# A change to a kernel

A Trainium2 kernel in raw Bass. Each change is traced through the code before it is run; then its result is given, and at the end why.

## The inputs

From the reference program:

~~~python
kernel_name = 'mk_gnn_resnorm_d2_gnn_r64_5ae1d5'
~~~

The reference program's inputs, by name, type and shape:

~~~text
x: float32 [50000, 128]
src: int32 [12500]
dst: int32 [12500]
edge_attr_128: float32 [12500, 128]
L0_gnn_W1: float32 [8, 128, 64]
L0_gnn_a1: float32 [8, 128]
L0_gnn_W2: float32 [512, 128]
L0_gnn_a2: float32 [256]
L1_gnn_W1: float32 [128, 256]
L1_gnn_b1: float32 [256]
L1_gnn_W2: float32 [256, 128]
L1_gnn_b2: float32 [128]
L1_gnn_eps: float32 []
~~~

## The kernel

This version passes the check below. Parts that the changes do not touch are left out, as marked.

~~~python
import math
import concourse.bass as bass
from concourse import mybir
from concourse.alu_op_type import AluOpType as ALU
from contextlib import ExitStack
F32 = mybir.dt.float32
BF16 = mybir.dt.bfloat16
I32 = mybir.dt.int32
ACT = mybir.ActivationFunctionType
AX = mybir.AxisListType
ds = bass.ds
def build_gnn(nc, x, src, dst, edge_attr, W1g, a1g, W2g, a2g, W1m, b1m, W2m, b2m, epsm, out):
    N, D = x.shape
    E = src.shape[0]
    P = 125
    T = E // P
    U = 4
    TURNS = T // U
    LO = 256
    HI = -(-N // LO)
    HH = HI // 2
    assert P * T == E and U * TURNS == T and 2 * HH == HI
    HEADS, _, FH = W1g.shape
    C2 = HEADS * FH // 128
    CHUNKS = N // (P * U)
    assert CHUNKS * P * U == N and CHUNKS % 4 == 0 and FH * HEADS == 512
    NONE = float(E)
    ROUND = float(1.5 * 2 ** 23)
    ctx = ExitStack()
    with ctx:
        def sb(name, shape, dt=F32):
            return ctx.enter_context(nc.sbuf_tensor(name, shape, dt))
        def bank(name, shape, dt=F32):
            return ctx.enter_context(nc.psum_tensor(name, shape, dt))
        def sem(name):
            return ctx.enter_context(nc.semaphore(name))
        def dram(name, shape, dt=F32):
            return nc.dram_tensor(name, shape, dt, kind="Internal").ap()
# ... lines 39 to 41 left out
        def carve(when, rows, *shape):
            size = math.prod(shape)
            at = room[when]
            room[when] = at + size
            assert at + size <= T * D
            flat = xs_room[0:rows, at:at + size]
            names = "abcd"[:len(shape)]
            return flat.rearrange(f"p ({' '.join(names)}) -> p {' '.join(names)}", **dict(zip(names, shape))) if len(shape) > 1 else flat
        def early(rows, *shape):
            return carve("early", rows, *shape)
        def late(rows, *shape):
            return carve("late", rows, *shape)
# ... lines 54 to 108 left out
        before = sb("before", [P, U * P])
# ... lines 110 to 119 left out
        SC = 10
# ... lines 121 to 149 left out
        x1_rows = dram("x1_rows", (2 * E, D))
        zero_row_stored = sem("zero_row_stored")
        xin = sb("xin", [P, 4, U, D])
        xex = sb("xex", [P, 4, U, D])
        res = sb("res", [P, 4, U, D])
        hin_t = sb("hin_t", [D, U * P])
        hid = sb("hid", [128, 2, U * P])
        post_sum = sb("post_sum", [P, 2, U, D])
        outb = sb("outb", [P, 4, U, D])
        stats = sb("stats", [P, 4, U, 6])
        moment = sb("moment", [P, 4, U, 2])
        rstd = sb("rstd", [P, 4, U])
        post_stat = sb("post_stat", [P, 4, U, 6])
        post_moment = sb("post_moment", [P, 4, U, 2])
        post_rstd = sb("post_rstd", [P, 4, U])
        x_loaded = [sem(f"x_loaded_{k}") for k in range(4)]
        out_stored = [sem(f"out_stored_{k}") for k in range(4)]
        x_exp = sem("x_exp")
        x_half = sem("x_half")
        x_plus_elu = sem("x_plus_elu")
        x_stats = sem("x_stats")
        x_moments = sem("x_moments")
        x_log = sem("x_log")
        x_rstd = sem("x_rstd")
        x1_ready = sem("x1_ready")
        hin_turned = sem("hin_turned")
        hin_t_ready = sem("hin_t_ready")
        hid_psum = sem("hid_psum")
        hid_ready = sem("hid_ready")
        y_psum = sem("y_psum")
        y_sum = sem("y_sum")
        y_stats = sem("y_stats")
        y_moments = sem("y_moments")
        y_log = sem("y_log")
        y_rstd = sem("y_rstd")
        y_out = sem("y_out")
        key_pad = sb("key_pad", [P, 2, T + 2])
# ... lines 187 to 250 left out
        after = sb("after", [P, T])
# ... lines 252 to 290 left out
        out_free = sem("out_free")
        hot_t_ps = pb[2][:].bitcast(BF16)
        def pipelined(engine, step):
            step(0, 0, 0)
            with engine.Fori(0, TURNS // 2) as pair:
                for half in range(2):
                    step(pair * 2 + (1 + half), 1 - half, pair + half)
        def ahead(engine, first, step):
            first(0, 0, 0)
            with engine.Fori(0, TURNS // 2) as pair:
                for half in range(2):
                    step(pair * 2 + half, 1 - half, pair + half)
            step(TURNS - 1, None, None)
        block = ctx.enter_context(nc.Block())
        @block.sync
        def _(sp):
            sp.dma_start(key_i[:, 0], src.rearrange("(p t) -> p t", t=T)).then_inc(keys_loaded, 16)
            sp.dma_start(key_i[:, 1], dst.rearrange("(p t) -> p t", t=T)).then_inc(keys_loaded, 16)
            sp.wait_ge(consts_ready, 1)
            for tab in meta_src + meta_dst:
                sp.dma_start(tab.rearrange("(p t) c -> p (t c)", p=P), zero[:]).then_inc(meta_zeroed, 16)
            sp.dma_start(w1g[:], W1g.rearrange("h d f -> d h f")).then_inc(weights_loaded, 16)
            sp.dma_start(a1b[:].rearrange("p h f -> p (h f)"), a1g.rearrange("h f -> (h f)").partition_broadcast(D)).then_inc(weights_loaded, 16)
            sp.dma_start(w2g[:, :, 0:D], W2g.rearrange("(c p) f -> p c f", p=128)).then_inc(weights_loaded, 16)
            sp.dma_start(a2b[:], a2g.partition_broadcast(128)).then_inc(weights_loaded, 16)
            sp.dma_start(w1m[:], W1m.rearrange("d (c f) -> d c f", c=2)).then_inc(weights_loaded, 16)
            sp.dma_start(w2m[:], W2m.rearrange("(c p) f -> p c f", p=128)).then_inc(weights_loaded, 16)
            sp.dma_start(b1[:], b1m.rearrange("(c p) -> p c", p=128), allow_slow_non_contiguous=True).then_inc(weights_loaded, 16)
            sp.dma_start(b2[:], b2m.partition_broadcast(3)).then_inc(weights_loaded, 16)
            sp.dma_start(eps1[:], epsm.partition_broadcast(128)).then_inc(weights_loaded, 16)
            sp.wait_ge(consts_ready, 1)
            sp.dma_start(g2[E:E + 1, :], zero[0:1, 0:D + 2]).then_inc(zero_row_stored, 16)
            x_chunks = x.rearrange("(n p u) d -> n p (u d)", p=P, u=U)
            out_chunks = out.rearrange("(n p u) d -> n p (u d)", p=P, u=U)
            def chunk(tensor, n):
                return tensor[ds(n, 1)].rearrange("o p f -> (o p) f")
            for k in range(4):
                sp.dma_start(xin[:, k].rearrange("p u d -> p (u d)"), x_chunks[k]).then_inc(x_loaded[k], 16)
            def node_turn(turn, load):
                for k in range(4):
                    n = turn * 4 + k
                    if load:
                        sp.wait_ge(x_plus_elu, n + 1)
                        sp.dma_start(xin[:, k].rearrange("p u d -> p (u d)"), chunk(x_chunks, n + 4)).then_inc(x_loaded[k], 16)
                    sp.wait_ge(y_out, n + 1)
                    sp.dma_start(chunk(out_chunks, n), outb[:, k].rearrange("p u d -> p (u d)")).then_inc(out_stored[k], 16)
                    sp.wait_ge(out_stored[k], turn * 16 + 16)
                    sp.sem_inc(out_free, 1)
            with sp.Fori(0, CHUNKS // 4 - 1) as turn:
                node_turn(turn, True)
            node_turn(CHUNKS // 4 - 1, False)
            for k, tabs in enumerate((meta_src, meta_dst)):
                for h in range(2):
                    sp.wait_ge(moved[k][h], 16 * T // 2)
            for k, tabs in enumerate((meta_src, meta_dst)):
                for h in range(2):
                    sp.dma_start(meta_in[:, k, h].rearrange("p t c -> p (t c)"),
                                 tabs[h].rearrange("(p t) c -> p (t c)", p=P)).then_inc(meta_loaded, 16)
            def keep_next(turn, k, use):
                sp.wait_ge(x_in[k], use * (32 * U) + 32 * U)
                sp.dma_start(xs_all[:, ds(turn * (U * D), U * D)], xs[:, k].rearrange("p u d -> p (u d)")).then_inc(xs_kept, 16)
                sp.wait_ge(xs_kept, turn * 16 + 16)
                sp.sem_inc(xs_free, 1)
                sp.wait_ge(x1_ready, turn + (CHUNKS + 1))
                sp.dma_start(x1_rows[ds(turn * (U * P) + E, U * P)].rearrange("(u p) d -> p u d", p=P),
                             res[:, 0]).then_inc(pe_x_stored, 16)
            def layer1(turn, k, use):
                if k is not None:
                    keep_next(turn + 1, k, use)
                sp.wait_ge(g2_ready, turn * U + 2 * U)
                sp.dma_start(g2[ds(turn * (U * P), U * P)].rearrange("(u p) d -> p u d", p=P),
                             g2s[:]).then_inc(g2_stored, 16)
                if k is not None:
                    sp.wait_ge(pe_x_stored, turn * 16 + 32)
                    sp.sem_inc(plain_free, 1)
                sp.wait_ge(g2_stored, turn * 16 + 16)
                sp.sem_inc(g2_free, 1)
# ... lines 368 to 371 left out
            def store_x1(turn, k, use):
                sp.wait_ge(x1_ready, turn + (CHUNKS + TURNS + 1))
                sp.dma_start(x1_rows[ds(turn * (U * P), U * P)].rearrange("(u p) d -> p u d", p=P),
                             res[:, 1 + k]).then_inc(x1_stored, 16)
                sp.wait_ge(x1_stored, turn * 16 + 16)
                sp.sem_inc(x1_free, 1)
            pipelined(sp, store_x1)
        @block.gpsimd
        def _(pool):
# ... lines 381 to 408 left out
            gp.iota(edge_no[:], [[1, T]], base=0, channel_multiplier=T,
                   allow_small_or_imprecise_dtypes=True).then_inc(pool_step, 1)
            pool.wait_ge(pool_step, 2)
            gp.tensor_copy(ident16[:], ident[:]).then_inc(consts_ready, 1)
            def split_run(count, w):
                pool.wait_ge(run_cast, count)
                gp.tensor_tensor(run16[:, w, 1], start_tab, run16[:, w, 0], ALU.subtract).then_inc(run_split, 1)
            ahead(pool, lambda turn, w, use: split_run(1, w),
# ... lines 417 to 440 left out
            def get_x(turn, k, first):
                if not first:
                    pool.wait_ge(xt_ready, turn * 2 - 1)
                    pool.sem_inc(pool_go, 1)
                    pool.wait_ge(x_plus_elu, turn + (CHUNKS - 1))
                    pool.sem_inc(pool_go, 1)
                    pool.wait_ge(xs_free, turn)
# ... lines 448 to 466 left out
            def g_slots(turn, k):
                pool.wait_ge(msg_ready, turn + T)
                pool.sem_inc(pool_go, 1)
                gp.tensor_copy(slots_b[:, k], meta_i[:, 0, ds(turn * U, U), 2]).then_inc(bslots_ready, 1)
                pool.wait_ge(bslots_ready, turn + 1)
                pool.sem_inc(pool_go, 1)
            def get_g(k, j):
                gp.indirect_dma_start(
                    out=g[:, k, j], out_offset=None, in_=g2,
                    in_offset=bass.IndirectOffsetOnAxis(ap=slots_b[:, k, j:j + 1], axis=0)).then_inc(g_in[k], 16)
            def out_slots(turn, list_no):
                gp.tensor_copy(slots_c[:], out_row[:, list_no, ds(turn * U, U)]).then_inc(cslots_ready, 1)
                pool.wait_ge(cslots_ready, turn + (TURNS * list_no + 1))
                pool.wait_ge(y_out, turn + (CHUNKS + TURNS * list_no + 1))
                pool.sem_inc(pool_go, 1)
            def put(turn, list_no, k, j, meanwhile):
                gp.indirect_dma_start(
                    out=out, out_offset=bass.IndirectOffsetOnAxis(ap=slots_c[:, j:j + 1], axis=0),
                    in_=outb[:, k, j], in_offset=None, bounds_check=N - 1, oob_is_err=False).then_inc(row_out, 16)
                meanwhile()
                pool.wait_ge(row_out, (turn * U + j) * 16 + (16 * T * list_no + 16))
                pool.sem_inc(row_free, 1)
# ... lines 489 to 492 left out
            for k in range(4):
                pool.wait_ge(out_stored[k], 16 * (CHUNKS // 4))
            with pool.Fori(0, TURNS // 2 - 1) as pair:
                for k in range(2):
# ... lines 497 to 501 left out
            def d_slots(turn, k, first):
                if not first:
                    pool.wait_ge(hin_ready, turn - 1)
                    pool.sem_inc(pool_go, 1)
                gp.tensor_copy(slots_d[:, k], meta_i[:, 1, ds(turn * U, U), 1:4]).then_inc(dslots_ready, 1)
                pool.wait_ge(dslots_ready, turn + 1)
                pool.sem_inc(pool_go, 1)
            def get_d(k, j, what, rows, table, arrived):
                gp.indirect_dma_start(
                    out=rows[:, j], out_offset=None, in_=table,
                    in_offset=bass.IndirectOffsetOnAxis(ap=slots_d[:, k, j, what:what + 1], axis=0)).then_inc(arrived[k], 16)
            def get_ae(k, j):
                get_d(k, j, 0, ra[:, k], x1_rows, ae_in)
                get_d(k, j, 2, ea[:, k], edge_attr, ae_in)
            def get_b(turn, k, first):
                if not first:
                    pool.wait_ge(y_sum, turn + (CHUNKS + TURNS))
                    pool.sem_inc(pool_go, 1)
                for j in range(U):
                    get_d(k, j, 1, res[:, 2 + k], x1_rows, b_in)
# ... lines 522 to 554 left out
        def _(dve):
            v = nc.vector
            def node_sum(n, xv, ex, u):
                flat = "p u d -> p (u d)"
                xv, ex, u = xv.rearrange(flat), ex.rearrange(flat), u.rearrange(flat)
                dve.wait_ge(x_exp, n + 1)
                v.scalar_tensor_tensor(u, ex, 1.0, xv, ALU.min, ALU.add).then_inc(x_half, 1)
                dve.wait_ge(x_half, n + 1)
                v.scalar_tensor_tensor(u, xv, 0.0, u, ALU.max, ALU.add).then_inc(x_plus_elu, 1)
                dve.wait_ge(x_plus_elu, n + 1)
                node_stats(n, u.rearrange("p (u d) -> p u d", d=D), None)
            def node_stats(n, u, k):
                for j in range(U):
                    last = v.bn_stats(stats[:, 0, j], u[:, j])
                last.then_inc(x_stats, 1)
            def node_moments(n, k):
                dve.wait_ge(x_stats, n + 1)
                dve.sem_inc(dve_go, 1)
                for j in range(U):
                    last = v.bn_aggr(moment[:, k, j], stats[:, 0, j])
                last.then_inc(x_moments, 1)
            def node_x1(n, u, k):
                dve.wait_ge(x_rstd, n + 1)
                for j in range(U):
                    last = v.tensor_scalar(u[:, j], u[:, j], moment[:, k, j, 0:1], rstd[:, k, j:j + 1],
                                           ALU.subtract, ALU.mult)
                last.then_inc(x1_ready, 1)
            def result_sum(n, r, k):
                dve.wait_ge(y_psum, n + 1)
                v.tensor_tensor(post_sum[:, k % 2].rearrange("p u d -> p (u d)"), pb[7][0:P, :], r.rearrange("p u d -> p (u d)"), ALU.add).then_inc(y_sum, 1)
                dve.wait_ge(y_sum, n + 2)
                for j in range(U):
                    last = v.bn_stats(post_stat[:, 0, j], post_sum[:, k % 2, j])
                last.then_inc(y_stats, 1)
                dve.wait_ge(y_stats, n + 1)
                dve.sem_inc(dve_go, 1)
                for j in range(U):
                    last = v.bn_aggr(post_moment[:, k, j], post_stat[:, 0, j])
                last.then_inc(y_moments, 1)
            def result(n, k):
                dve.wait_ge(y_rstd, n + 1)
                for j in range(U):
                    last = v.tensor_scalar(outb[:, k, j], post_sum[:, k % 2, j], post_moment[:, k, j, 0:1],
                                           post_rstd[:, k, j:j + 1], ALU.subtract, ALU.mult)
                last.then_inc(y_out, 1)
            dve.wait_ge(keys_loaded, 32)
            v.tensor_scalar(digit_i[:, :, 0], key_i[:], 8, None, ALU.logical_shift_right)
# ... lines 602 to 610 left out
            def one_hots(turn, j, k, w):
                t = turn * U + j
                v.tensor_scalar(hot[:, w, j, k, 0:HI], digits[:, 0:HI], digit[:, k, 0, ds(t, 1)], None, ALU.is_equal)
                return v.tensor_scalar(hot[:, w, j, k, HI:], digits[:], digit[:, k, 1, ds(t, 1)], None, ALU.is_equal)
# ... lines 615 to 652 left out
            def all_hots(turn, w):
                for j in range(U):
                    for k in range(2):
                        last = one_hots(turn, j, k, w)
                last.then_inc(hot_ready, 1)
# ... lines 658 to 692 left out
            dve.wait_ge(found_kept, TURNS + 1)
            def step(ins, n):
                ins.then_inc(bulk_step, 1)
                dve.wait_ge(bulk_step, n)
# ... lines 697 to 723 left out
                v.tensor_reduce(wa[:, k], wa_tmp[:, k], AX.X, ALU.add)
                last = v.tensor_reduce(w2g[:, :, D + k], w2_tmp[:, k], AX.X, ALU.add)
            def part_step(ins, n):
                ins.then_inc(weights_step, 1)
                dve.wait_ge(weights_step, n)
            part_step(v.tensor_copy(b2_part[:, 0], b2[:]), 2)
            part_step(v.tensor_tensor(b2_rest[:, 0], b2[:], b2_part[:, 0], ALU.subtract), 3)
            part_step(v.tensor_copy(b2_part[:, 1], b2_rest[:, 0]), 4)
            part_step(v.tensor_tensor(b2_rest[:, 1], b2_rest[:, 0], b2_part[:, 1], ALU.subtract), 5)
            part_step(v.tensor_scalar(b2_rest[:, 2], b2_part[:, 0], ident[0:3, 0:1], None, ALU.mult), 6)
            part_step(v.scalar_tensor_tensor(b2_rest[:, 2], b2_part[:, 1], ident[0:3, 1:2], b2_rest[:, 2], ALU.mult, ALU.add), 7)
            v.scalar_tensor_tensor(b2_parts[:], b2_rest[:, 1], ident[0:3, 2:3], b2_rest[:, 2], ALU.mult, ALU.add).then_inc(weights_ready, 1)
            def node_group(n, k, before):
                if before:
                    node_sum(n + 2, xin[:, (k + 2) % 4], xex[:, (k + 2) % 4], res[:, (k + 2) % 4])
                    node_moments(n + 2, (k + 2) % 4)
                result_sum(n, res[:, k], k)
                if before:
                    node_x1(n + 2, res[:, (k + 2) % 4], (k + 2) % 4)
                dve.wait_ge(out_free, n + 1)
                result(n, k)
            for n in range(2):
                node_sum(n, xin[:, n], xex[:, n], res[:, n])
                node_moments(n, n)
                node_x1(n, res[:, n], n)
            with dve.Fori(0, CHUNKS // 4 - 1) as turn:
                for k in range(4):
                    node_group(turn * 4 + k, k, True)
            for k in range(4):
                node_group(CHUNKS - 4 + k, k, k < 2)
            dve.wait_ge(meta_loaded, 64)
            v.tensor_tensor(meta[:], meta_in[:, :, 0], meta_in[:, :, 1], ALU.add).then_inc(meta_ready, 1)
            dve.wait_ge(meta_ready, 1)
            step(v.tensor_copy(key_pad[:, :, 1:T + 1], meta[:, :, :, 0]), 8)
            step(v.tensor_copy(meta_i[:], meta[:]), 9)
            dve.wait_ge(next_psum, 1)
            step(v.tensor_tensor(next_key[:], pb[2][0:P, 0:2 * T].rearrange("p (k t) -> p k t", k=2),
                                 key_pad[:, :, 1:T + 1], ALU.is_equal), 10)
            step(v.scalar_tensor_tensor(next_key[:], next_key[:], float(4 * N), key_pad[:, :, 1:T + 1],
                                        ALU.mult, ALU.add), 11)
            v.tensor_copy(out_row[:], next_key[:]).then_inc(lists_ready, 1)
            def same_keys(turn, list_no, rows, count):
                v.tensor_copy(key_now[:], key_pad[:, list_no, ds(turn * U, U + 1)]).then_inc(key_now_ready, 1)
                dve.wait_ge(key_now_ready, count)
                dve.wait_ge(key_rows, count)
                for j in range(U):
                    row = rows[0:P, j * P:(j + 1) * P]
                    v.tensor_scalar(same[:, j], row, key_now[:, j + 1:j + 2], None, ALU.is_equal)
                    last = v.tensor_scalar(carry[:, j], row, key_now[:, j:j + 1], pick_last[:, 0:1],
                                           ALU.is_equal, ALU.mult)
                last.then_inc(same_ready, 1)
            def message(turn, j):
                dve.wait_ge(esc_ready, turn + 1)
                dve.wait_ge(h_psum, turn * U + (j + 1))
                v.tensor_tensor(msg[:, j % 2].rearrange("p (h f) -> p h f", h=HEADS),
                                pb[4 + j % 2][0:P, :].rearrange("p (h f) -> p h f", h=HEADS),
                                esc[:, j].unsqueeze(2).broadcast_to([P, HEADS, FH]), ALU.mult).then_inc(msg_ready, 1)
            def mean(turn, j):
                dve.wait_ge(agg_ready, turn * U + (j + 2))
                v.tensor_scalar(rsum[:, j], agg[:, j, HEADS * FH:], 1e-16, None, ALU.add).then_inc(rsum_step, 1)
                dve.wait_ge(rsum_step, turn * U + (j + 1))
                v.reciprocal(rsum[:, j], rsum[:, j]).then_inc(rsum_ready, 1)
                dve.wait_ge(rsum_ready, turn * U + (j + 1))
                v.tensor_tensor(hp[:, j % 2].rearrange("p (h f) -> p h f", h=HEADS),
                                agg[:, j, 0:HEADS * FH].rearrange("p (h f) -> p h f", h=HEADS),
                                rsum[:, j].unsqueeze(2).broadcast_to([P, HEADS, FH]), ALU.mult).then_inc(hp_ready, 1)
            def elu(turn, j):
                dve.wait_ge(hex_ready, turn * U + (j + 1))
                v.tensor_scalar(hex_[:, j % 2], hex_[:, j % 2], 1.0, -1.0, ALU.min, ALU.add).then_inc(helu_half, 1)
                dve.wait_ge(helu_half, turn * U + (j + 1))
                v.scalar_tensor_tensor(hex_[:, j % 2], hp[:, j % 2], 0.0, hex_[:, j % 2], ALU.max, ALU.add).then_inc(helu_ready, 1)
            def scores_of(turn):
                dve.wait_ge(scores_psum, turn + 1)
                scores = pb[3][0:P, 256:256 + U * HEADS]
                flat = lr[:].rearrange("p u h -> p (u h)")
                v.tensor_scalar(flat, scores, 0.2, None, ALU.mult).then_inc(lr_half, 1)
                dve.wait_ge(lr_half, turn + 1)
                v.tensor_tensor(flat, flat, scores, ALU.max).then_inc(lr_ready, 1)
            def plain_sum(turn, k):
                dve.wait_ge(plain_free, turn + 1)
                node_sum(turn + CHUNKS, xd[:, k], xex[:, 0], res[:, 0])
                node_moments(turn + CHUNKS, 0)
            def layer1_first(turn, k, use):
                same_keys(turn, 0, pb[2], turn + 1)
                scores_of(turn)
                plain_sum(turn, k)
                message(turn, 0)
                message(turn, 1)
                node_x1(turn + CHUNKS, res[:, 0], 0)
# ... lines 813 to 837 left out
            def s2_do(ins, n):
                ins.then_inc(s2_step, 1)
                dve.wait_ge(s2_step, n)
# ... lines 841 to 855 left out
            def old_sum(turn, list_no, k, r):
                dve.wait_ge(y_out, turn + (CHUNKS + TURNS * list_no))
                result_sum(turn + (CHUNKS + TURNS * list_no), r, k)
            def old_result(turn, list_no, k):
                dve.wait_ge(row_free, turn * U + (T * list_no + 1))
                result(turn + (CHUNKS + TURNS * list_no), k)
            def layer2(turn, k, use):
# ... lines 863 to 884 left out
                if old:
                    old_result(turn - 1, 0, 1 - k)
                dve.wait_ge(x_exp, group + 1)
                dve.wait_ge(x1_free, turn + 1)
                flat = "p u d -> p (u d)"
                x1 = res[:, 1 + k]
                v.scalar_tensor_tensor(x1.rearrange(flat), xex[:, 0].rearrange(flat), 1.0,
                                       xs_all[:, ds(turn * (U * D), U * D)], ALU.min, ALU.add).then_inc(x_half, 1)
                dve.wait_ge(x_half, group + 1)
                v.scalar_tensor_tensor(x1.rearrange(flat), h2[:].rearrange(flat), 0.0, x1.rearrange(flat),
                                       ALU.max, ALU.add).then_inc(x_plus_elu, 1)
                dve.wait_ge(x_plus_elu, group + 1)
                node_stats(group, x1, 0)
                node_moments(group, 0)
                node_x1(group, x1, 0)
            dve.wait_ge(out_free, CHUNKS + 4)
            pipelined(dve, layer2)
            def network2(turn, k, use):
                same_keys(turn, 1, pb[2], turn + (2 * TURNS + 1))
                dve.wait_ge(ae_in[k], use * (32 * U) + 32 * U)
                dve.wait_ge(b_in[k], use * (16 * U) + 16 * U)
                v.tensor_tensor(sqr[:, 0], ra[:, k], res[:, 2 + k], ALU.mult).then_inc(squares, 1)
                v.tensor_tensor(ea[:, k], ea[:, k], ra[:, k], ALU.add).then_inc(relu_step, 1)
                dve.wait_ge(squares, turn * 3 + 3)
# ... lines 909 to 931 left out
                dve.wait_ge(hin_turned, turn + (CHUNKS + TURNS))
                v.scalar_tensor_tensor(hin_d[:], res[:, 2 + k], eps1[0:P, 0:1], agg2[:, :, 0:D], ALU.mult, ALU.add).then_inc(hin_ready, 1)
                if isinstance(turn, int):
                    old_result(TURNS - 1, 0, (TURNS - 1) % 2)
# ... lines 936 to 941 left out
        def _(pe):
# ... lines 943 to 960 left out
            te.matmul(pb[2][0:HH, 0:4], above[0:HH, 0:HH], rowsum[:].rearrange("p k h -> p (k h)"), start=True, stop=True)
            te.matmul(pb[2][0:HH, 4:6], ones[0:HH, 0:HH], rowsum[:, :, 0], start=True, stop=True).then_inc(bases_ready, 1)
            def turn_digits(turn, w, half):
                pe.wait_ge(hot_t_ready, turn * 2 + (half + 1))
                for j in range(2):
                    for k in range(2):
                        for h in range(2):
                            o = 4 * j + 2 * k + h
                            last = te.transpose(hot_t_ps[0:HH, o * 128:o * 128 + P],
                                                hot[:, w, half * 2 + j, k, h * HH:(h + 1) * HH], ident16[0:P, 0:P])
                last.then_inc(hot_t_psum, 1)
            def look_up(out_bank, j, tables):
                for k in range(2):
                    for h in range(2):
                        for d in range(2):
                            last = te.matmul(out_bank[0:P, k * LO:(k + 1) * LO], hot_t[:, j, 2 * k + h, 0:P], tables(d, k, h),
                                             start=(h == 0 and d == 0), stop=(h == 1 and d == 1))
                return last
# ... lines 979 to 1009 left out
            pe.wait_ge(weights_ready, 1)
            def turn_hin(n, src_rows, ready, value):
                pe.wait_ge(ready, value)
                pe.wait_ge(hin_t_ready, n + 1)
                for j in range(U):
                    last = te.transpose(pb[4][:, j * P:(j + 1) * P], src_rows[:, j], ident[0:P, 0:P])
                last.then_inc(hin_turned, 1)
            def hidden(n):
                pe.wait_ge(hin_t_ready, n + 2)
                for c in range(2):
                    pe.wait_ge(hid_ready, n * 2 + c + 1)
                    te.matmul(pb[5 + c][:, 0:U * P], w1m[:, c], hin_t[:], start=True, stop=True).then_inc(hid_psum, 1)
            def output_tile(n, j):
                if j == 0:
                    pe.wait_ge(y_sum, n + 1)
                    pe.wait_ge(hid_ready, n * 2 + 4)
                    te.matmul(pb[7][0:P, :], ones16[:], b2_parts[:].unsqueeze(1).broadcast_to([3, U, D]), start=True, stop=False)
                for c in range(2):
                    last = te.matmul(pb[7][0:P, j * D:(j + 1) * D], hid[:, c, j * P:(j + 1) * P], w2m[:, c],
                                     start=False, stop=(j == U - 1 and c == 1))
                if j == U - 1:
                    last.then_inc(y_psum, 1)
            def output(n):
                for j in range(U):
                    output_tile(n, j)
            turn_hin(0, res[:, 0], x1_ready, 1)
            with pe.Fori(0, CHUNKS // 4 - 1) as turn:
                for k in range(4):
                    n = turn * 4 + k
                    hidden(n)
                    turn_hin(n + 1, res[:, (k + 1) % 4], x1_ready, n + 2)
                    output(n)
            for k in range(4):
                n = CHUNKS - 4 + k
                hidden(n)
                if k < 3:
                    turn_hin(n + 1, res[:, k + 1], x1_ready, n + 2)
                output(n)
            pe.wait_ge(bulk_step, 9)
            nxt = pb[2][0:P, 0:2 * T]
            te.matmul(nxt, shift[:], key_pad[:, :, 1:T + 1], start=True, stop=False)
            te.matmul(nxt, wrap[:], key_pad[:, :, 2:T + 2], start=False, stop=True).then_inc(next_psum, 1)
            def key_row(count):
                pe.wait_ge(key_now_ready, count)
                for j in range(U):
                    last = te.matmul(pb[2][0:P, j * P:(j + 1) * P],
                                     key_now[:, j + 1:j + 2].broadcast_to([P, P]),
                                     ident[0:P, 0:P], start=True, stop=True)
                last.then_inc(key_rows, 1)
            pe.wait_ge(lists_ready, 1)
            def turn_x(turn, c, rows):
                pe.wait_ge(xt_ready, turn * 2 + (c + 1))
                for j in range(U):
                    last = te.transpose(pb[1][:, j * P:(j + 1) * P], rows[:, j], ident[0:P, 0:P])
                last.then_inc(x_turned, 1)
            def scores_of(turn):
                pe.wait_ge(xt_ready, turn * 2 + 3)
                for j in range(U):
                    for k in range(2):
                        last = te.matmul(pb[3][0:P, 256 + j * HEADS:256 + (j + 1) * HEADS], xt[:, k, j * P:(j + 1) * P], wa[:, k],
                                         start=(k == 0), stop=(k == 1))
                last.then_inc(scores_psum, 1)
            def heads(turn, j):
                pe.wait_ge(msg_ready, turn * U + j if j else turn * U + 1)
                te.matmul(pb[4 + j % 2][0:P, :], xt[:, 1, j * P:(j + 1) * P], w1g[:].rearrange("d h f -> d (h f)"),
                          start=True, stop=True).then_inc(h_psum, 1)
            def add_up(turn, j):
                if j == 0:
                    pe.wait_ge(same_ready, turn + 2)
                    pe.wait_ge(esc_ready, turn + 1)
                pe.wait_ge(msg_ready, turn * U + (j + 2))
                pe.wait_ge(agg_ready, turn * U + (j + 1))
                a0 = agg[:, (j - 1) % U]
                for o, m, b in ((pb[6][0:P, :], msg[:, j % 2], a0[:, 0:512]), (pb[7][0:P, 0:HEADS], esc[:, j], a0[:, 512:])):
                    te.matmul(o, same[:, j], m, start=True, stop=False)
                    last = te.matmul(o, carry[:, j], b, start=False, stop=True)
                last.then_inc(agg_psum, 1)
            def turn_xx(turn, j):
                pe.wait_ge(helu_ready, turn * U + (j + 1))
                pe.wait_ge(xx_ready, turn * U + (j + 1))
                for c in range(C2):
                    last = te.transpose(pb[0][:, c * P:(c + 1) * P], hex_[:, j % 2, c * 128:(c + 1) * 128], ident[0:P, 0:P])
                last.then_inc(xx_psum, 1)
            def project(turn, j):
                pe.wait_ge(xx_ready, turn * U + (j + 2))
                pe.wait_ge(g2_ready, turn * U + (j + U))
                for c in range(C2):
                    last = te.matmul(pb[3][0:P, 0:D + 2], xx_t[:, c], w2g[:, c], start=(c == 0), stop=(c == C2 - 1))
                last.then_inc(g2_psum, 1)
            def layer1_first(turn, k, use):
                pe.wait_ge(x_in[k], 32 * U)
                turn_x(turn, 0, xs[:, k])
                key_row(turn + 1)
                turn_x(turn, 1, xd[:, k])
                scores_of(turn)
                heads(turn, 0)
                heads(turn, 1)
# ... lines 1107 to 1143 left out
            def add_up_rows(turn, width, round_no, meanwhile):
                pe.wait_ge(same_ready, turn + (round_no * TURNS + 2))
                pe.wait_ge(msg_ready, turn + (T + (round_no - 1) * TURNS + 2))
                for j in range(U):
                    pe.wait_ge(agg_ready, turn * U + (round_no * T + j + 1))
                    o = pb[3][0:P, 0:width]
                    te.matmul(o, same[:, j], msg2[:, j, 0:width], start=True, stop=False)
                    te.matmul(o, carry[:, j], agg2[:, (j - 1) % U, 0:width], start=False, stop=True).then_inc(agg_psum, 1)
                    meanwhile(j)
            def layer2(turn, k, use):
                n = turn + (CHUNKS - 1)
                old = not isinstance(turn, int)
                key_row(turn + (TURNS + 1))
                if old:
                    turn_hin(n, res[:, 2 - k], x1_ready, turn + (CHUNKS + TURNS))
                    hidden(n)
                add_up_rows(turn, D + 1, 1, lambda j: output_tile(n, j) if old else None)
            pipelined(pe, layer2)
            def network2(turn, k, use):
                n = turn + (CHUNKS + TURNS - 1)
                key_row(turn + (2 * TURNS + 1))
                if isinstance(turn, int):
                    turn_hin(n, res[:, 1], x1_ready, CHUNKS + 2 * TURNS)
                else:
                    turn_hin(n, hin_d, hin_ready, turn)
                hidden(n)
                add_up_rows(turn, D, 2, lambda j: output_tile(n, j))
# ... lines 1171 to 1176 left out
        def _(act):
# ... lines 1178 to 1193 left out
            def cast_run(w):
                a.copy(run16[:, w, 0], start_tab).then_inc(run_cast, 1)
            def first_tables(turn, w, use):
                act.wait_ge(tables_ready, 1)
                cast_run(w)
            def places(turn, nxt, use):
                for half in range(2):
                    act.wait_ge(hot_t_psum, turn * 2 + (half + 1))
                    a.copy(hot_t[:, 2 * half:2 * half + 2, :, 0:P],
                           hot_t_ps[0:HH, :].rearrange("p (u o e) -> p u o e", u=2, o=4)[:, :, :, 0:P]).then_inc(hot_t_ready, 1)
                if nxt is not None:
                    act.wait_ge(run_updated, turn + 2)
                    cast_run(nxt)
            ahead(act, first_tables, places)
            def exp_x(n, xv, k):
                a.activation(xex[:, k], xv, ACT.Exp).then_inc(x_exp, 1)
            def rstd_of(n, mom, r, moments, log, ready, k):
                act.wait_ge(moments, n + 1)
                a.activation(r[:, k], mom[:, k, :, 1], ACT.Ln, bias=ln_eps[0:P, 0:1]).then_inc(log, 1)
                act.wait_ge(log, n + 1)
                a.activation(r[:, k], r[:, k], ACT.Exp, scale=-0.5).then_inc(ready, 1)
            def x_rstd_of(n, k):
                rstd_of(n, moment, rstd, x_moments, x_log, x_rstd, k)
            def y_rstd_of(n, k):
                rstd_of(n, post_moment, post_rstd, y_moments, y_log, y_rstd, k)
            def copy_hin(n, scaled):
                act.wait_ge(hin_turned, n + 1)
                scale = eps1[:, 0:1] if scaled else 1.0
                a.activation(hin_t[:], pb[4][:, 0:U * P], ACT.Copy if not scaled else ACT.Identity, scale=scale).then_inc(hin_t_ready, 1)
            def relus(n):
                for c in range(2):
                    act.wait_ge(hid_psum, n * 2 + c + 1)
                    a.activation(hid[:, c], pb[5 + c][:, 0:U * P], ACT.Relu, bias=b1[:, c:c + 1]).then_inc(hid_ready, 1)
            act.wait_ge(weights_ready, 1)
            for n in range(3):
                act.wait_ge(x_loaded[n], 16)
                exp_x(n, xin[:, n], n)
            x_rstd_of(0, 0)
            x_rstd_of(1, 1)
            copy_hin(0, True)
            with act.Fori(0, CHUNKS // 4 - 1) as turn:
                for k in range(4):
                    n = turn * 4 + k
                    act.wait_ge(x_loaded[(k + 3) % 4], turn * 16 + (32 if k >= 1 else 16))
                    exp_x(n + 3, xin[:, (k + 3) % 4], (k + 3) % 4)
                    relus(n)
                    copy_hin(n + 1, True)
                    x_rstd_of(n + 2, (k + 2) % 4)
                    y_rstd_of(n, k)
            for k in range(4):
                n = CHUNKS - 4 + k
                if k < 1:
                    act.wait_ge(x_loaded[3], 16 * (CHUNKS // 4))
                    exp_x(n + 3, xin[:, 3], 3)
                relus(n)
                if k < 3:
                    copy_hin(n + 1, True)
                if k < 2:
                    x_rstd_of(n + 2, k + 2)
                y_rstd_of(n, k)
            def copy_xt(turn, c):
                act.wait_ge(x_turned, turn * 2 + (c + 1))
                a.copy(xt[:, c], pb[1][:, 0:U * P]).then_inc(xt_ready, 1)
            def exp_scores(turn):
                act.wait_ge(lr_ready, turn + 2)
                a.activation(esc[:], lr[:], ACT.Exp, scale=-1.0).then_inc(esc_ready, 1)
            def copy_agg(turn, j):
                act.wait_ge(agg_psum, turn * U + (j + 1))
                a.copy(agg[:, j, 0:512], pb[6][0:P, :])
                a.copy(agg[:, j, 512:], pb[7][0:P, 0:HEADS]).then_inc(agg_ready, 1)
            def exp_h(turn, j):
                act.wait_ge(hp_ready, turn * U + (j + 1))
                a.activation(hex_[:, j % 2], hp[:, j % 2], ACT.Exp).then_inc(hex_ready, 1)
            def copy_xx(turn, j):
                act.wait_ge(xx_psum, turn * U + (j + 1))
                a.copy(xx_t[:], pb[0][:, 0:C2 * P].rearrange("p (c e) -> p c e", c=C2)).then_inc(xx_ready, 1)
            def copy_g2(turn, j):
                act.wait_ge(g2_psum, turn * U + (j + 1))
                if j == 0:
                    act.wait_ge(g2_free, turn + 1)
                a.copy(s2_all[:, ds(turn * U + j, 1)], pb[3][0:P, D:D + 1])
                a.copy(g2s[:, j], pb[3][0:P, 0:D + 2]).then_inc(g2_ready, 1)
            def layer1_first(turn, k, use):
                copy_xt(turn, 0)
                copy_xt(turn, 1)
                exp_x(turn, xd[:, k], 0)
                exp_scores(turn)
                x_rstd_of(turn + CHUNKS, 0)
# ... lines 1282 to 1309 left out
            def copy_agg2(turn, width, round_no):
                for j in range(U):
                    act.wait_ge(agg_psum, turn * U + (round_no * T + j + 1))
                    a.copy(agg2[:, j, 0:width], pb[3][0:P, 0:width]).then_inc(agg_ready, 1)
            def layer2(turn, k, use):
# ... lines 1315 to 1319 left out
                act.wait_ge(sc2_ready, turn + 1)
                a.activation(msg2[:, :, D], sc2[:, 0], ACT.Exp, scale=-1.0).then_inc(e2_ready, 1)
                if old:
                    relus(n)
# ... lines 1324 to 1330 left out
            def network2(turn, k, use):
# ... lines 1332 to 1335 left out
                act.wait_ge(b_in[k], use * (16 * U) + 16 * U)
                a.activation(sqr[:, 2], res[:, 2 + k], ACT.Square).then_inc(squares, 1)
                relus(n)
                act.wait_ge(sim_step, turn * 6 + 1)
                a.activation(simt[:, 2:4], simt[:, 0:2], ACT.Ln).then_inc(norm_log, 1)
                act.wait_ge(norm_log, turn + 1)
                a.activation(simt[:, 2:4], simt[:, 2:4], ACT.Exp, scale=0.5).then_inc(norm_ready, 1)
                copy_agg2(turn, D, 2)
                y_rstd_of(n, (TURNS - 1) % 2 if isinstance(turn, int) else k)
# ... lines 1345 to 1349 left out
_INS = ["x", "src", "dst", "edge_attr_128", "L0_gnn_W1", "L0_gnn_a1", "L0_gnn_W2", "L0_gnn_a2",
        "L1_gnn_W1", "L1_gnn_b1", "L1_gnn_W2", "L1_gnn_b2", "L1_gnn_eps"]
def kernel(**inputs):
# ... lines 1353 to 1358 left out
    for name in _INS:
# ... lines 1360 to 1362 left out
        args.append(nc.dram_tensor(f"in_{name}_dram", a.shape, _mybir.dt.from_np(a.dtype), kind="ExternalInput").ap())
    args.append(nc.dram_tensor("out_0_dram", (50000, 128), _mybir.dt.float32, kind="ExternalOutput").ap())
# ... lines 1365 to 1368 left out
~~~

## The check

Each version is built for the chip and then run in the instruction-level simulator with its race detector on. The run must end, and the outputs must be finite and agree with the reference within bounds. A version can fail by a data race, a semaphore race, a deadlock, NaN or inf, wrong values, a read of memory that it has not written, or a refusal by the build. The simulator fills memory that was never written with NaN and refuses most reads of bytes that still belong to an earlier tile.

## Change 1, to the kernel above

~~~diff
--- before.py
+++ after.py
@@ -159,6 +159,8 @@
         stats = sb("stats", [P, 4, U, 6])
         moment = sb("moment", [P, 4, U, 2])
         rstd = sb("rstd", [P, 4, U])
+        bias = sb("bias", [P, 4, U])
+        post_bias = sb("post_bias", [P, 4, U])
         post_stat = sb("post_stat", [P, 4, U, 6])
         post_moment = sb("post_moment", [P, 4, U, 2])
         post_rstd = sb("post_rstd", [P, 4, U])
@@ -171,6 +173,8 @@
         x_moments = sem("x_moments")
         x_log = sem("x_log")
         x_rstd = sem("x_rstd")
+        x_bias = sem("x_bias")
+        y_bias = sem("y_bias")
         x1_ready = sem("x1_ready")
         hin_turned = sem("hin_turned")
         hin_t_ready = sem("hin_t_ready")
@@ -301,6 +305,16 @@
                 for half in range(2):
                     step(pair * 2 + half, 1 - half, pair + half)
             step(TURNS - 1, None, None)
+        def each_group(engine, step):
+            for k in range(4):
+                step(k, k, 0)
+            with engine.Fori(0, CHUNKS // 4 - 2) as use:
+                for k in range(4):
+                    step(use * 4 + (4 + k), k, use + 1)
+            for k in range(4):
+                step(CHUNKS - 4 + k, k, CHUNKS // 4 - 1)
+        def there(group, ahead_by):
+            return not isinstance(group, int) or 0 <= group + ahead_by < CHUNKS
         block = ctx.enter_context(nc.Block())
         @block.sync
         def _(sp):
@@ -733,24 +747,31 @@
             part_step(v.tensor_scalar(b2_rest[:, 2], b2_part[:, 0], ident[0:3, 0:1], None, ALU.mult), 6)
             part_step(v.scalar_tensor_tensor(b2_rest[:, 2], b2_part[:, 1], ident[0:3, 1:2], b2_rest[:, 2], ALU.mult, ALU.add), 7)
             v.scalar_tensor_tensor(b2_parts[:], b2_rest[:, 1], ident[0:3, 2:3], b2_rest[:, 2], ALU.mult, ALU.add).then_inc(weights_ready, 1)
-            def node_group(n, k, before):
-                if before:
-                    node_sum(n + 2, xin[:, (k + 2) % 4], xex[:, (k + 2) % 4], res[:, (k + 2) % 4])
-                    node_moments(n + 2, (k + 2) % 4)
+            def bias_of(n, k, mom, r, b, ready, biased):
+                dve.wait_ge(ready, n + 1)
+                v.scalar_tensor_tensor(b[:, k], mom[:, k, :, 0], -1.0, r[:, k], ALU.mult, ALU.mult).then_inc(biased, 1)
+            def x_bias_of(n, k):
+                bias_of(n, k, moment, rstd, bias, x_rstd, x_bias)
+            def y_bias_of(n, k):
+                bias_of(n, k, post_moment, post_rstd, post_bias, y_rstd, y_bias)
+            def node_group(n, k, use):
+                if there(n, -1):
+                    y_bias_of(n - 1, (k + 3) % 4)
+                if there(n, 2):
+                    x_bias_of(n + 2, (k + 2) % 4)
+                if there(n, 3):
+                    node_sum(n + 3, xin[:, (k + 3) % 4], xex[:, (k + 3) % 4], res[:, (k + 3) % 4])
+                    node_moments(n + 3, (k + 3) % 4)
+                if there(n, -2):
+                    dve.wait_ge(y_out, n - 1)
                 result_sum(n, res[:, k], k)
-                if before:
-                    node_x1(n + 2, res[:, (k + 2) % 4], (k + 2) % 4)
-                dve.wait_ge(out_free, n + 1)
-                result(n, k)
-            for n in range(2):
+            for n in range(3):
                 node_sum(n, xin[:, n], xex[:, n], res[:, n])
                 node_moments(n, n)
-                node_x1(n, res[:, n], n)
-            with dve.Fori(0, CHUNKS // 4 - 1) as turn:
-                for k in range(4):
-                    node_group(turn * 4 + k, k, True)
-            for k in range(4):
-                node_group(CHUNKS - 4 + k, k, k < 2)
+                if n < 2:
+                    x_bias_of(n, n)
+            each_group(dve, node_group)
+            y_bias_of(CHUNKS - 1, 3)
             dve.wait_ge(meta_loaded, 64)
             v.tensor_tensor(meta[:], meta_in[:, :, 0], meta_in[:, :, 1], ALU.add).then_inc(meta_ready, 1)
             dve.wait_ge(meta_ready, 1)
@@ -1032,19 +1053,13 @@
             def output(n):
                 for j in range(U):
                     output_tile(n, j)
+            def node_group(n, k, use):
+                hidden(n)
+                if there(n, 1):
+                    turn_hin(n + 1, res[:, (k + 1) % 4], x1_ready, n + 2)
+                output(n)
             turn_hin(0, res[:, 0], x1_ready, 1)
-            with pe.Fori(0, CHUNKS // 4 - 1) as turn:
-                for k in range(4):
-                    n = turn * 4 + k
-                    hidden(n)
-                    turn_hin(n + 1, res[:, (k + 1) % 4], x1_ready, n + 2)
-                    output(n)
-            for k in range(4):
-                n = CHUNKS - 4 + k
-                hidden(n)
-                if k < 3:
-                    turn_hin(n + 1, res[:, k + 1], x1_ready, n + 2)
-                output(n)
+            each_group(pe, node_group)
             pe.wait_ge(bulk_step, 9)
             nxt = pb[2][0:P, 0:2 * T]
             te.matmul(nxt, shift[:], key_pad[:, :, 1:T + 1], start=True, stop=False)
@@ -1225,32 +1240,42 @@
                     act.wait_ge(hid_psum, n * 2 + c + 1)
                     a.activation(hid[:, c], pb[5 + c][:, 0:U * P], ACT.Relu, bias=b1[:, c:c + 1]).then_inc(hid_ready, 1)
             act.wait_ge(weights_ready, 1)
-            for n in range(3):
+            def node_x1(n, k):
+                act.wait_ge(x_bias, n + 1)
+                for j in range(U):
+                    last = a.activation(res[:, k, j], res[:, k, j], ACT.Identity, bias=bias[:, k, j:j + 1], scale=rstd[:, k, j:j + 1])
+                last.then_inc(x1_ready, 1)
+            def result(n, k):
+                act.wait_ge(y_bias, n + 1)
+                act.wait_ge(out_free, n + 1)
+                for j in range(U):
+                    last = a.activation(outb[:, k, j], post_sum[:, k % 2, j], ACT.Identity, bias=post_bias[:, k, j:j + 1],
+                                        scale=post_rstd[:, k, j:j + 1])
+                last.then_inc(y_out, 1)
+            def node_group(n, k, use):
+                if there(n, 4):
+                    act.wait_ge(x_loaded[k], use * 16 + 32)
+                    exp_x(n + 4, xin[:, k], k)
+                if there(n, 2):
+                    node_x1(n + 2, (k + 2) % 4)
+                relus(n)
+                if there(n, -1):
+                    result(n - 1, (k + 3) % 4)
+                if there(n, 1):
+                    copy_hin(n + 1, True)
+                if there(n, 3):
+                    x_rstd_of(n + 3, (k + 3) % 4)
+                y_rstd_of(n, k)
+            for n in range(4):
                 act.wait_ge(x_loaded[n], 16)
                 exp_x(n, xin[:, n], n)
-            x_rstd_of(0, 0)
-            x_rstd_of(1, 1)
+            for n in range(3):
+                x_rstd_of(n, n)
+                if n < 2:
+                    node_x1(n, n)
             copy_hin(0, True)
-            with act.Fori(0, CHUNKS // 4 - 1) as turn:
-                for k in range(4):
-                    n = turn * 4 + k
-                    act.wait_ge(x_loaded[(k + 3) % 4], turn * 16 + (32 if k >= 1 else 16))
-                    exp_x(n + 3, xin[:, (k + 3) % 4], (k + 3) % 4)
-                    relus(n)
-                    copy_hin(n + 1, True)
-                    x_rstd_of(n + 2, (k + 2) % 4)
-                    y_rstd_of(n, k)
-            for k in range(4):
-                n = CHUNKS - 4 + k
-                if k < 1:
-                    act.wait_ge(x_loaded[3], 16 * (CHUNKS // 4))
-                    exp_x(n + 3, xin[:, 3], 3)
-                relus(n)
-                if k < 3:
-                    copy_hin(n + 1, True)
-                if k < 2:
-                    x_rstd_of(n + 2, k + 2)
-                y_rstd_of(n, k)
+            each_group(act, node_group)
+            result(CHUNKS - 1, 3)
             def copy_xt(turn, c):
                 act.wait_ge(x_turned, turn * 2 + (c + 1))
                 a.copy(xt[:, c], pb[1][:, 0:U * P]).then_inc(xt_ready, 1)
~~~

### Trace

1. The diff in order.
 - Buffers `bias` and `post_bias`, each `[P, 4, U]` F32, are added (16 floats, 64 bytes per partition each).
 - Semaphores `x_bias` and `y_bias` are added.
 - Helpers `each_group` (first four groups, a `Fori`, last four) and `there` (range test on Python ints, true for loop values) are added.
 - DVE: `bias_of`, `x_bias_of` and `y_bias_of` are new. `node_group` now sums chunk n+3, waits on `y_out`, and no longer calls `node_x1` or `result`. The prologue covers three chunks.
 - PE: the same three calls are rewritten over `each_group`.
 - ACT: `node_x1` (writes `res`, increments `x1_ready`) and `result` (writes `outb`, increments `y_out`) arrive. `exp_x` moves one chunk further ahead, to n+4. The prologue covers four exps and three rstds.
 - The sync block's `node_turn` has no hunk.

2. Sizes and loops. `CHUNKS` is 50000 / (125·4) = 100. `each_group` runs n = 0..3 with use 0, then `Fori(0, 23)` for n = 4..95 with use 1..23, then n = 96..99 with use 24. Each n occurs once. `there(0, -1)` is false and `there(96, 4)` is false, so the borders match chunks 0..99. The added buffers come to 128 bytes per partition, too little to need a sum here.

3. Operands of `bias_of`. `mom[:, k, :, 0]` is `[P, U]` with a step of two floats, `r[:, k]` is `[P, U]`, and both start at partition 0, so the two-quadrant hazard of VectorE does not arise. On ACT, `Identity` takes scale and bias as `[P, 1]` pointers; the Trainium skill's ScalarE page gives `func(scale * in + bias)` with per-partition pointers. The value is x·rstd − mean·rstd, algebraically the old result. `bias` is written by DVE before `x_bias` is incremented, and ACT waits `x_bias` at n + 1 before reading. Nothing unwritten is read.

4. Does the ACT/DVE prologue finish? DVE: sum 0, moments 0, then `x_bias_of(0)` waits `x_rstd` 1. ACT: exps 0..3 need `x_loaded[n]` 16 from SP's four initial loads; `x_rstd_of(0)` needs `x_moments` 1; `node_x1(0)` needs `x_bias` 1. The same follows for chunk 1. `x_rstd_of(2)` needs `x_moments` 3, from DVE's third sum. `copy_hin(0)` needs `hin_turned` 1, and PE's `turn_hin(0)` needs `x1_ready` 1, given by `node_x1(0)`. The prologue ends, provided `hin_t_ready` starts at 1, as `hidden`'s n + 2 implies.

5. Group 0.
 - ACT waits `x_loaded[0]` at 0·16 + 32 = 32. SP's turn 0, k = 0 waits `x_plus_elu` 1 (DVE sum 0, done) and issues the load of chunk 4. That arrives, and `exp_x(4)` runs. Overwriting `xex[:, 0]` is safe, because the load was held back until sum 0 had read it.
 - `node_x1(2)` waits `x_bias` 3. DVE's group 0 runs `x_bias_of(2)` after `x_rstd` 3, so it is met.
 - `relus(0)` waits on `hidden(0)`, which PE issues. `result(-1)` is skipped. `copy_hin(1)` follows `turn_hin(1)`, which needs `x1_ready` 2. `x_rstd_of(3)` needs DVE's sum of chunk 3, in its group 0.
 - `y_rstd_of(0)` needs `y_moments` 1 from `result_sum(0)`, which needs `y_psum` 1 from PE. All are reachable.

6. Group 1 on ACT opens with `act.wait_ge(x_loaded[k], use * 16 + 32)`: k = 1, use = 0, so `x_loaded[1]` must reach 32. It stands at 16 from the initial load. Who supplies the second 16? The only printed increment beyond the initial one is in `node_turn`, turn 0, k = 1: `sp.dma_start(xin[:, k]..., chunk(x_chunks, n + 4)).then_inc(x_loaded[k], 16)`, the load of chunk 5.

7. Can SP reach that line? Its stream runs k = 0 first: load chunk 4, then `sp.wait_ge(y_out, n + 1)` with n = 0, so `y_out` must be 1, then the store, the wait on `out_stored[0]` 16, `sem_inc(out_free, 1)`, and only then k = 1. So the load of chunk 5 follows `y_out` 1.

8. Who raises `y_out` to 1? The DVE calls to `result` in the node phase are removed; what remains there (`old_result`) belongs to the later layers. The first increment is now on ACT, in `result(0, 0)`. `node_group(1)` calls it as `result(n - 1, (k + 3) % 4)`, after `exp_x(5)`, `node_x1(3)` and `relus(1)`. Group 0 did not call it, since `there(0, -1)` is false.

9. Might `y_out` carry an initial credit, as `out_free` seems to? The SP wait of n + 1 guards the store of `outb` slot n, so a credit would let an unfinished chunk be stored. DVE's new `dve.wait_ge(y_out, n - 1)` for result n−2, and `out_slots` waiting for turn + CHUNKS + … + 1, fit a count starting at zero. So the cycle stands:
 - ACT waits in front of `exp_x(5)` for the load of chunk 5.
 - SP waits in front of that load for `y_out` 1.
 - `y_out` 1 comes only from ACT's `result(0)`, behind the blocked wait.
 
 An engine's waits sit in its own instruction stream, and the Trainium skill gives ScalarE's queue as strict FIFO, so `result(0)` cannot pass the wait.

10. The older order as a test of the reading: ACT group n took `exp_x(n + 3)`, loaded by SP's chunk n−1 step, which stands behind `y_out` ≥ n−1, i.e. `result(n−2)` on DVE. That was a different engine and an earlier chunk, whose `y_rstd` came from ACT group n−2, ahead of the wait for that load, so no loop existed. The change both moved the exp one chunk on and put `result` behind it on the same queue.

11. Remaining places, briefly. At the stop DVE has done `y_bias_of(0)`, `x_bias_of(3)` and is in `node_sum(4)`, whose `xex` data came from `exp_x(4)`. Its write to `res[:, 0]` follows `result_sum(0)`, whose sum DVE has waited for (`y_sum` 2), and PE's transpose of chunk 0 preceded `y_psum` 1. `post_sum` slot 1 is fresh in group 1. PE stays in issue order: `hidden(1)` runs, then `turn_hin(2)` with `x1_ready` 3 from `node_x1(2)`. No unordered access appears before the stop. Later layers are never reached, so the change of `x1_ready` and `y_out` from ACT back to DVE increments does not come into play.

12. Weighing. Arithmetic, operands and early orderings hold. The wait cycle among ACT, SP and `result(0)` is certain on every schedule, at the second chunk group, with nothing printed that breaks it. The left-out lines lie outside `node_turn` and the new ACT `node_group`. The forecast is a hang: ACT stuck at `x_loaded[1]` ≥ 32, SP stuck at `y_out` ≥ 1.

Verdict before the run: it deadlocks (chance of passing: 3 in 100).

### Result

The version deadlocked.

~~~text
DeadlockException: Deadlock detected!
simulate(): machine quiescent with 52 timeline(s) still parked — deadlock:
  core 0 I-2310: parked on SemWait { wait: SyncWait { sync_type: semaphore, id: 163, ant_name: Some("y_psum"), wait_mode: sem_ge_imm, wait_value: Some(2), wait_reg: None }, receive_overhead_ns: 7 }
  core 0 I-4260: parked on SemWait { wait: SyncWait { sync_type: semaphore, id: 162, ant_name: Some("hid_ready"), wait_mode: sem_ge_imm, wait_value: Some(6), wait_reg: None }, receive_overhead_ns: 29 }
[cut]
~~~

## Trying a fix

Step 6 found it. In the cut message, `hid_ready` 6 is PE's `output_tile(1, 0)` (1·2 + 4) lacking `relus(1)`, and `y_psum` 2 is DVE's `result_sum(1)` behind it. `exp_x(n + 4)` must follow `result(n - 1)`; moving it within ACT's group leaves SP untouched.

~~~diff
--- before.py
+++ after.py
@@ -1254,7 +1254,4 @@
                 last.then_inc(y_out, 1)
             def node_group(n, k, use):
-                if there(n, 4):
-                    act.wait_ge(x_loaded[k], use * 16 + 32)
-                    exp_x(n + 4, xin[:, k], k)
                 if there(n, 2):
                     node_x1(n + 2, (k + 2) % 4)
@@ -1267,4 +1264,7 @@
                     x_rstd_of(n + 3, (k + 3) % 4)
                 y_rstd_of(n, k)
+                if there(n, 4):
+                    act.wait_ge(x_loaded[k], use * 16 + 32)
+                    exp_x(n + 4, xin[:, k], k)
             for n in range(4):
                 act.wait_ge(x_loaded[n], 16)
~~~

SP reaches the load of chunk n+4 after `y_out` n, which `result(n - 1)` now supplies earlier in the same ACT group. DVE needs `exp_x(n + 4)` only for `node_sum(n + 4)` in its group n+1, so no new cycle closes. Counts and buffers stay as they were. The remaining risk is a fault in a later group or layer that the early stop hid, such as `x1_ready` and `y_out` passing from ACT to DVE. Chance of passing: 80 in 100.

The patched version passed the check.

The run confirms that moving the exp breaks the cycle and that the hand-over of `x1_ready` and `y_out` to DVE holds in the simulator; the patched version was not run on a chip. The patch cures the fault but gives up the exp's extra lead in ACT's order: `exp_x(n + 4)` now ends group n, directly before group n+1, at whose head the older code had it. "must follow" holds only for SP's order as printed: `node_turn` could instead issue the load of chunk n+4 before waiting for `y_out` n.

## Why change 1 failed

Waits and the work that satisfies them must not form a ring through the program order of the queues, however many it passes. That follows from the order of the code; the Trainium skill's page on hangs names unsatisfiable semaphore waits as a cause. Before the change the load that ACT group n awaited, that of chunk n+3, stood behind `result(n - 2)` on DVE. The `y_rstd` for that `result` came from ACT group n-2, so ACT's wait could not hold back the `y_out` that SP needed for the load. A chip would hang too (not run).

The trace in hindsight. The forecast was right; steps 6 to 8 decided it.

Step 11 is false where it says DVE "is in `node_sum(4)`". That sum waits `x_exp` 5, which `exp_x(4)` in ACT group 0 supplies, so it finishes, and DVE parks later, in `result_sum(1)`.

Step 9 takes a zero start for `y_out`, and step 4 a start of 1 for `hin_t_ready`, from the counts of later waits, since the initialising lines are left out. The deadlock fits a zero `y_out`, the parked waits show that the prologue and group 0 finished, and the pass of the patched version agrees with both.

To carry over. When work that signals another queue moves to a new engine or a later place, or a wait moves in front of it, trace whether that engine first waits for something that depends, directly or through further queues, on the signal; here, a prefetch load behind an output wait.
